# A change to a kernel

A Trainium2 kernel in raw Bass. Each change is traced through the code before it is run; then its result is given, and at the end why.

## The inputs

The reference program's inputs, by name, type and shape:

~~~text
x: float32 [32, 32, 512]
itok_B_0_15: int32 [32]
itok_B_0_23: int32 [32]
itok_B_0_7: int32 [32]
itok_B_8_3872: int32 [32]
L0_cond_weights: float32 [16, 32, 32]
L1_cond_W: float32 [512, 512]
L1_cond_b: float32 [512]
L1_cond_lora_As: float32 [32, 512, 16]
L1_cond_lora_Bs: float32 [32, 16, 512]
L2_cond_W: float32 [512, 512]
L2_cond_Wr: float32 [8, 512]
L2_cond_A: float32 [8, 16, 512]
L2_cond_B: float32 [8, 512, 16]
L3_cond_log_dt: float32 [32]
L3_cond_C: float32 [32, 64, 2]
L3_cond_log_A_real: float32 [32, 64]
L3_cond_A_imag: float32 [32, 64]
L3_cond_D: float32 [32]
~~~

## The kernel

This version passes the check below. Parts that the changes do not touch are left out, as marked.

~~~python
import math
from contextlib import ExitStack
import numpy as np
import concourse.bass as bass
from concourse import mybir
F32 = mybir.dt.float32
F16 = mybir.dt.float16
I32 = mybir.dt.int32
U32 = mybir.dt.uint32
# ... lines 10 to 15 stand in the diff
TWO_PI = 2.0 * math.pi
PI_DOWN = 3.1415925
def cut(value, bits):
# ... lines 19 to 25 left out
def cond_resid_kernel(nc, x, cond, slot, lang, length, W0, W1, b1, lora_A, lora_B,
                      W2, Wr, A2, B2, log_dt, C, log_A_real, A_imag, D, out):
    NB, NH, T = x.shape
    KC = T // P
    R = lora_A.shape[2]
    E = Wr.shape[0]
    N = A_imag.shape[1]
    NTOK = NB * NH
    G0 = P // NH
    NG0 = NB // G0
    GA = P // R
    NGA = NB // GA
    TA = GA * NH
    NT = NTOK // P
    HT = P // NB
    HALF = NTOK // 2
    LB = 32
    LA = T // LB
# ... lines 44 to 46 left out
    KPAD = T + P
    assert 2 * N == P and E * R == P and T == KC * P and E == 8
    kern_dram = nc.dram_tensor("conv_kernels", [NH * 2, KPAD], F16)
    with ExitStack() as ctx:
        def sb(name, shape, dt=F32):
            return ctx.enter_context(nc.sbuf_tensor(name, shape, dt))
        def sem(name):
            return ctx.enter_context(nc.semaphore(name))
        ident = sb("ident", [P, P])
# ... lines 56 to 77 left out
        bias_sb = sb("bias_sb", [P, KC])
# ... lines 79 to 82 left out
        w1t = sb("w1t", [P, 2, KC, T], F16)
        w2t = sb("w2t", [P, 2, KC, T], F16)
        awt = sb("awt", [P, 2, KC, AW], F16)
        b2t = sb("b2t", [P, 2, T], F16)
        la16 = sb("la16", [P, 2, KC, NB, R], F16)
        lb16 = sb("lb16", [P, 2, NGA, T], F16)
        xt16 = sb("xt16", [P, 2, KC, NTOK], F16)
        lora_h = sb("lora_h", [P, NGA, P])
        lora_h16 = sb("lora_h16", [P, 2, NGA, TA], F16)
        x2_sb = sb("x2_sb", [P, 2, NH, NB // 2])
        x2t16 = sb("x2t16", [P, 2, KC, NH, NB], F16)
# ... lines 94 to 97 left out
        w1_nat = wide[0].rearrange("p (k i) -> p k i", k=KC)
        w2_nat = w1_nat
        out_sb = wide[0].rearrange("p (k i) -> p k i", i=T)
        la_sb = wide[1].rearrange("p (b j) -> p b j", b=NB)
        lb_sb = wide[2].rearrange("p (g o) -> p g o", g=NGA)
# ... lines 103 to 111 left out
        K0 += NH * LA
        sin_a = toep_flat[:, K0:K0 + NH * LA].rearrange("p (h a) -> p h a", h=NH)
        K0 += NH * LA
# ... lines 115 to 133 stand in the diff
        zt = sb("zt", [P, 4, NH])
        D_row = sb("D_row", [LA, NH])
        logit = sb("logit", [P, NT, E])
# ... lines 137 to 148 left out
        bank = [ctx.enter_context(nc.psum_tensor(f"bank{i}", [P, 512], F32)) for i in range(8)]
# ... lines 150 to 153 left out
        def add_unit(key, b):
            unit[key] = (b, used[b])
            used[b] += 1
        for g in range(NG0):
            add_unit(("l0", g), (4 + g) % 8)
        add_unit(("z", 0), 4)
        for k in range(KC):
# ... lines 161 to 191 stand in the diff
            b, n = unit[key]
            if n:
                eng.wait_ge(free[b], n)
        def await_unit(eng, key):
            b, n = unit[key]
            eng.wait_ge(full[b], n + 1)
        def await_read(eng, key):
            b, n = unit[key]
            eng.wait_ge(free[b], n + 1)
        def full_of(key):
            return full[unit[key][0]]
        def free_of(key):
            return free[unit[key][0]]
# ... lines 205 to 207 left out
        x_in = [sem(f"x_in{g}") for g in range(NG0)]
        w1_in = sem("w1_in")
        w2_in = sem("w2_in")
        a2_in = sem("a2_in")
        b1_in = sem("b1_in")
        b2_in = sem("b2_in")
        bias_ready = sem("bias_ready")
        s4_in = sem("s4_in")
        c_in = sem("c_in")
        d_in = sem("d_in")
        la_in = [sem(f"la_in{j}") for j in range(NGA)]
        w0_in = [sem(f"w0_in{g}") for g in range(NG0)]
        lb_in = [sem(f"lb_in{j}") for j in range(NGA)]
# ... lines 221 to 224 left out
        lora_zeroed = sem("lora_zeroed")
# ... lines 226 to 228 left out
        chain = sem("dve_chain")
        eye_added1 = sem("eye_added1")
        eye_added2 = sem("eye_added2")
# ... lines 232 to 235 left out
        half_angle = sem("half_angle")
        half_trig = sem("half_trig")
        rates_ready = sem("rates_ready")
        z_ready = sem("z_ready")
        x1_hi = sem("x1_hi")
        x1_ready = sem("x1_ready")
        la_scaled = sem("la_scaled")
        la_hi = sem("la_hi")
        la_ready = sem("la_ready")
# ... lines 245 to 250 stand in the diff
        decay_ready = sem("decay_ready")
        mag_ready = sem("mag_ready")
# ... lines 253 to 259 stand in the diff
        toep_in = [sem(f"toep_in{g}") for g in range(NT)]
        w2_hi = sem("w2_hi")
        a2_hi = sem("a2_hi")
        b2_hi = sem("b2_hi")
        w2_ready = sem("w2_ready")
        x2_hi = sem("x2_hi")
        x2_ready = sem("x2_ready")
# ... lines 267 to 280 left out
        @block.sync
        def _(sp):
            sp.dma_start(cond_bc[:, :], bass.AP(cond.tensor, 0, [[0, P], [1, NB]])).then_inc(cond_in, 16)
# ... lines 284 to 290 stand in the diff
                sp.load(regs, slot_bc[0:1, b0:b0 + GATHER])
                for i, reg in enumerate(regs):
                    row = sp.snap(reg, min_val=0, max_val=lora_A.shape[0] - 1)
# ... lines 294 to 299 stand in the diff
            for g in range(NG0):
                await_unit(sp, ("l0", g))
            sp.dma_start(a2_nat, A2.rearrange("e r i -> (e r) i")).then_inc(a2_in, 16)
            sp.dma_start(wr_nat, Wr).then_inc(a2_in, 16)
            for k in range(KC):
                sp.dma_start(b2_nat[:, k], B2[:, k * P:(k + 1) * P, :].rearrange("e p r -> p e r")).then_inc(b2_in, 16)
            sp.dma_start(D_row[:, :], bass.AP(D.tensor, 0, [[0, LA], [1, NH]])).then_inc(d_in, 16)
            sp.dma_start(ids_i[:, 0:1], lang.rearrange("(b a) -> b a", a=1)).then_inc(ids_in, 16)
            sp.dma_start(ids_i[:, 1:2], length.rearrange("(b a) -> b a", a=1)).then_inc(ids_in, 16)
            sp.wait_ge(k_ready, 1)
            sp.dma_start(kern_rows[:, 0:T].rearrange("(h c) (a b) -> a (h c) b", c=2, b=LB),
                         k16[:, :, :, :].rearrange("a h c b -> a (h c) b")).then_inc(k_put, 16)
            sp.wait_ge(k_put, 16)
            sp.wait_ge(zeros_put, 16)
            for g in range(NT):
                rows = 2 * HT
                src = bass.AP(kern_rows.tensor, g * rows * KPAD, [[1, P], [KPAD, rows], [1, T]])
                sp.dma_start(toep[:, g * HT:(g + 1) * HT, :, :].rearrange("p h c t -> p (h c) t"),
                             src).then_inc(toep_in[g], 16)
            for t in range(NT - 1):
                sp.wait_ge(out_ready, t + 1)
                sp.dma_start(out_rows(t, 0, T), out_sb[:, t % 4, :]).then_inc(out_put[t % 4], 16)
            sp.wait_ge(last_ready, 1)
            sp.dma_start(out_rows(NT - 1, 0, T // 2), out_sb[:, (NT - 1) % 4, 0:T // 2]).then_inc(out_put[4], 16)
# ... lines 324 to 327 left out
        def _(pool):
            count = [0]
            def link(ins):
                count[0] += 1
                ins.then_inc(pool_chain, 1)
                pool.wait_ge(pool_chain, count[0])
# ... lines 334 to 349 left out
            nc.gpsimd.iota(powers_i[:, 0:LB], pattern=[[-1, LB]], base=LB - 1, channel_multiplier=0).then_inc(steps_ready, 1)
            nc.gpsimd.iota(powers_i[:, LB:NL], pattern=[[-LB, LA]], base=T - LB, channel_multiplier=0).then_inc(steps_ready, 1)
# ... lines 352 to 359 left out
            await_read(pool, ("z", 0))
# ... lines 361 to 363 left out
                                    powers[:, :].unsqueeze(1).to_broadcast([P, NH, NL]), ALU.mult).then_inc(decay_ready, 1)
            for j in range(NGA):
                pool.wait_ge(la_hi, j + 1)
# ... lines 367 to 373 stand in the diff
            nc.gpsimd.iota(steps_i, pattern=[[1, T]], base=0, channel_multiplier=0).then_inc(steps_ready, 1)
            link(nc.gpsimd.memset(zeros16[:, :], 0.0))
            pool.dma_start(kern_rows[:, T:], zeros16[:, :]).then_inc(zeros_put, 16)
            for i, (m, n) in enumerate(l1_order[:-1]):
# ... lines 378 to 383 stand in the diff
                    pool.wait_ge(out_put[t % 4], 16 * (t // 4))
                c = slice(T // 2 if t == NT - 1 else 0, T)
                nc.gpsimd.tensor_tensor(out_sb[:, t % 4, c], conv_out[:, t % 2, c], x_sb[:, t, c],
                                        ALU.add).then_inc(out_ready, 1)
        @block.scalar
        def _(act):
            act.dma_start(sX[:, 0:N], log_A_real).then_inc(s4_in, 16)
            act.dma_start(sX[:, N:N + 1], log_dt.rearrange("(h a) -> h a", a=1)).then_inc(s4_in, 16)
            act.dma_start(sAi[:, :], A_imag).then_inc(s4_in, 16)
            act.dma_start(sC[:, :, :], C).then_inc(c_in, 16)
            act.dma_start(b1_nat, b1.rearrange("(k p) -> k p", p=P)).then_inc(b1_in, 16)
            def x1_high(g):
# ... lines 396 to 406 stand in the diff
                nc.scalar.activation(la_sb[:, B, :], la_sb[:, B, :], ACT.Copy, scale=WS).then_inc(la_scaled, 1)
                act.wait_ge(la_scaled, j + 1)
                nc.scalar.activation(la16[:, 0, :, B], la_sb[:, B, :].rearrange("p b (k r) -> p k b r", k=KC),
                                     ACT.Copy).then_inc(la_hi, 1)
            def lb_high(j):
                act.wait_ge(lb_in[j], 16)
                nc.scalar.activation(lb_sb[:, j, :], lb_sb[:, j, :], ACT.Copy, scale=WS).then_inc(lb_scaled, 1)
# ... lines 414 to 426 stand in the diff
            nc.scalar.activation(trig_b[N:P], tab_th[N:P, :, 0:LB], ACT.Sin).then_inc(trig_ready, 1)
            nc.scalar.activation(cos_a, tab_abs[:, :, LB:NL], ACT.Sin, bias=half_pi[:, :],
# ... lines 429 to 436 stand in the diff
                for q in range(2):
                    rows = slice(q * N, (q + 1) * N)
                    ins = nc.scalar.activation(lora_h16[rows, 0, J, q * P:(q + 1) * P], lora_h[rows, J, :], ACT.Copy)
                ins.then_inc(lh_hi, 1)
            def w2t_high(k):
                await_unit(act, ("w2t", k))
                nc.scalar.activation(w2t[:, 0, k, :], ps(("w2t", k))[:, :], ACT.Copy, scale=WS).then_inc(w2_hi, 1)
            def a2_high():
                await_unit(act, ("a2t", 0))
                nc.scalar.activation(awt[:, 0, :, 0:P], ps(("a2t", 0))[:, :].rearrange("p (k n) -> p k n", k=KC),
                                     ACT.Copy, scale=WS).then_inc(a2_hi, 1)
                await_unit(act, ("wrt", 0))
                nc.scalar.activation(awt[:, 0, :, P:AW], ps(("wrt", 0))[:, 0:KC * E].rearrange("p (k n) -> p k n", k=KC),
                                     ACT.Copy, scale=WS).then_inc(a2_hi, 1)
            def b2_high():
                await_unit(act, ("b2t", 0))
                nc.scalar.activation(b2t[:, 0, :], ps(("b2t", 0))[:, :], ACT.Copy, scale=WS).then_inc(b2_hi, 1)
            act.wait_ge(bias_ready, 1)
            for i, (m, n) in enumerate(l1_order):
                await_unit(act, ("l1", (m, n)))
                if i >= 2:
                    act.wait_ge(x2_ready, i - 1)
                nc.scalar.activation(x2_sb[:, i % 2], ps(("l1", (m, n)))[:, :].rearrange("p (b h) -> p h b", h=NH),
                                     ACT.Identity, bias=bias_sb[:, m:m + 1],
                                     scale=1.0 / WS).then_inc(free_of(("l1", (m, n))), 1)
                await_read(act, ("l1", (m, n)))
# ... lines 463 to 468 stand in the diff
                    a2_high()
# ... lines 470 to 475 stand in the diff
            def gh_high(i):
                await_unit(act, ("gt", i))
                nc.scalar.activation(gh16[:, 0, 2 * i:2 * i + 2, :],
                                     ps(("gt", i))[:, 0:2 * P].rearrange("p (t n) -> p t n", t=2), ACT.Copy).then_inc(gt_hi, 1)
            def x3_sum(t):
                await_unit(act, ("l2", t))
                nc.scalar.activation(x_sb[:, t, :], ps(("l2", t))[:, :], ACT.Copy, scale=1.0 / WS).then_inc(free_of(("l2", t)), 1)
            def x3t_high(t):
                await_unit(act, ("x3t", t))
# ... lines 485 to 492 stand in the diff
                    x3t_high(i - 2)
            act.wait_ge(out_ready, NT)
            act.dma_start(out_rows(NT - 1, T // 2, T), out_sb[:, (NT - 1) % 4, T // 2:T]).then_inc(out_put[4], 16)
        @block.vector
        def _(dve):
            count = [0]
            V = nc.vector
            def link(ins):
# ... lines 501 to 507 stand in the diff
                link(V.scalar_tensor_tensor(r, ki, -LN2_HI, src, ALU.mult, ALU.add))
                link(V.scalar_tensor_tensor(r, ki, -LN2_LO, r, ALU.mult, ALU.add))
# ... lines 510 to 515 stand in the diff
            def reduce_angle(th, ki):
                link(V.tensor_scalar(ki, th, 1.0 / TWO_PI, None, ALU.mult))
                for part in (PI_HI, PI_LO):
# ... lines 519 to 526 stand in the diff
                                 w0_mask[:, :].unsqueeze(1).to_broadcast([P, NG0, G0]), ALU.mult))
            link(V.reduce_sum(cond_sum[:, :], cond_own[:, :, :], axis=mybir.AxisListType.X))
# ... lines 529 to 531 left out
            V.scalar_tensor_tensor(w0_index[:, :], cond_sum[:, :], float(NH), lane_mod[:, 0:1].to_broadcast([P, NG0]),
                                   ALU.mult, ALU.add).then_inc(w0_index_ready, 1)
# ... lines 534 to 538 left out
            V.scalar_tensor_tensor(lb_index[:, :], slot_sum[:, :], R * WS / 2.0, lane_mod[:, 1:2].to_broadcast([P, NGA]),
                                   ALU.mult, ALU.add).then_inc(lb_index_ready, 1)
            V.tensor_tensor(half_mask[:, :], lora_mask[:, 0:G0], lora_mask[:, G0:GA], ALU.add).then_inc(half_mask_ready, 1)
            def w0_pair(i):
                G = slice(2 * i, 2 * i + 2)
                dve.wait_ge(w0_in[2 * i], 16)
                dve.wait_ge(w0_in[2 * i + 1], 16)
                for b in range(G0):
                    own = slice(b * NH, (b + 1) * NH)
                    ins = V.tensor_tensor(w0_diag[own, G, own], w0_blocks[own, G, :],
                                          ident[own, own].unsqueeze(1).to_broadcast([NH, 2, NH]), ALU.add)
                ins.then_inc(w0_ready, 1)
            def x1_low(g):
                dve.wait_ge(x1_hi, g + 1)
# ... lines 553 to 562 stand in the diff
            dre, dim = small[:, 3, 0:N], small[:, 4, 0:N]
            V.tensor_scalar(dre, rate, dt, -1.0, ALU.mult, ALU.mult).then_inc(rates_ready, 1)
            V.tensor_scalar(dim, sAi[:, :], dt, None, ALU.mult).then_inc(rates_ready, 1)
            dve.wait_ge(rates_ready, 2)
            for half in range(2):
                V.tensor_copy(zcat[:, 0, half, :], dre).then_inc(z_ready, 1)
                V.tensor_copy(zcat[:, 1, half, :], dim).then_inc(z_ready, 1)
            w0_pair(1)
            ha, hc = small[:, 8, 0:N], small[:, 9, 0:N]
            link(V.tensor_scalar(ha, dim, 0.5, None, ALU.mult))
# ... lines 573 to 602 stand in the diff
            link(V.tensor_tensor(em1, q, p2, ALU.mult))
            link(V.tensor_tensor(em1, em1, e1, ALU.add))
            link(V.tensor_scalar(e1, em1, 1.0, None, ALU.add))
# ... lines 606 to 615 left out
            dve.wait_ge(lora_zeroed, 1)
            def lora_masked(i):
                await_unit(dve, ("la", i))
                J = slice(2 * i, 2 * i + 2)
                V.tensor_tensor(lora_h[:, J, :].rearrange("p j (b h) -> p j b h", b=G0),
                                ps(("la", i))[:, 0:2 * P].rearrange("p (j b h) -> p j b h", j=2, b=G0),
                                half_mask[:, :].unsqueeze(1).unsqueeze(3).to_broadcast([P, 2, G0, NH]),
                                ALU.mult).then_inc(free_of(("la", i)), 1)
            def lora_low(i):
                dve.wait_ge(lh_hi, i + 1)
                J = slice(2 * i, 2 * i + 2)
                for q in range(2):
                    rows, own = slice(q * N, (q + 1) * N), slice(q * P, (q + 1) * P)
                    ins = V.tensor_tensor(lora_h16[rows, 1, J, own], lora_h[rows, J, :], lora_h16[rows, 0, J, own],
                                          ALU.subtract)
                ins.then_inc(lh_ready, 1)
            lora_masked(0)
# ... lines 633 to 638 stand in the diff
            link(V.reciprocal(inv, t0))
            link(V.scalar_tensor_tensor(t0, er, -1.0, rate, ALU.mult, ALU.mult))
# ... lines 641 to 651 left out
            link(V.tensor_tensor(zcat[:, 2, 0, :], t0, t1, ALU.subtract))
            link(V.tensor_tensor(t2, cr, fi, ALU.mult))
            link(V.tensor_tensor(t0, ci, fr, ALU.mult))
# ... lines 655 to 666 stand in the diff
            dve.wait_ge(trig_ready, 4)
            V.tensor_tensor(trig_b, trig_b, tab_mag[:, :, 0:LB], ALU.mult).then_inc(pq_ready, 1)
            link(V.tensor_tensor(cos_a, cos_a,
                                 zt[:, 2, :].unsqueeze(2).to_broadcast([P, NH, LA]), ALU.mult))
            link(V.tensor_tensor(sin_a, sin_a,
# ... lines 672 to 689 stand in the diff
                V.tensor_copy(ids[q * NB:(q + 1) * NB, :], ids_i[:, :]).then_inc(ids_ready, 1)
            link(V.tensor_copy(steps[:, :], steps_i))
# ... lines 692 to 703 stand in the diff
            dve.wait_ge(a2_hi, 2)
            V.scalar_tensor_tensor(awt[:, 1, :, P:AW], ps(("wrt", 0))[:, 0:KC * E].rearrange("p (k n) -> p k n", k=KC), WS,
                                   awt[:, 0, :, P:AW], ALU.mult, ALU.subtract).then_inc(free_of(("wrt", 0)), 1)
# ... lines 707 to 709 left out
            V.tensor_tensor(dst[:, 1], x2_sb[:, (len(l1_order) - 1) % 2], dst[:, 0], ALU.subtract).then_inc(x2_last, 1)
# ... lines 711 to 713 left out
            V.scalar_tensor_tensor(b2t[:, 1, :], ps(("b2t", 0))[:, :], WS, b2t[:, 0, :],
                                   ALU.mult, ALU.subtract).then_inc(free_of(("b2t", 0)), 1)
            def logits(t):
                await_unit(dve, ("aw", t // 2))
                at = (t % 2) * AW
                link(V.scalar_tensor_tensor(logit[:, t, :], ps(("aw", t // 2))[:, at + P:at + AW], 1.0 / WS,
                                            lang_bias[:, :], ALU.mult, ALU.add))
                link(V.max(top_v[:, t, :], logit[:, t, :]))
                link(V.max_index(top_i[:, t, :], top_v[:, t, :], logit[:, t, :]))
            for s in range(2):
# ... lines 724 to 726 left out
                V.tensor_tensor(gdiff[:, S], top_v[:, S, 1], top_v[:, S, 0], ALU.subtract).then_inc(gap_ready, 1)
# ... lines 728 to 737 left out
                for t in range(s * 4, s * 4 + 4):
                    at = (t % 2) * AW
                    ins = V.tensor_tensor(gated_h[:, t, :].rearrange("p (e r) -> p e r", e=E),
                                          ps(("aw", t // 2))[:, at:at + P].rearrange("p (e r) -> p e r", e=E),
                                          gates[:, t, :].unsqueeze(2).to_broadcast([P, E, R]), ALU.mult)
                    if t % 2 == 1:
                        ins.then_inc(free_of(("aw", t // 2)), 1)
            def gh_low(i):
                dve.wait_ge(gt_hi, i + 1)
                V.tensor_tensor(gh16[:, 1, 2 * i:2 * i + 2, :], ps(("gt", i))[:, 0:2 * P].rearrange("p (t n) -> p t n", t=2),
                                gh16[:, 0, 2 * i:2 * i + 2, :], ALU.subtract).then_inc(free_of(("gt", i)), 1)
            def x3t_low(t):
                dve.wait_ge(x3t_hi, t + 1)
                V.tensor_tensor(xt16[:, 1, :, t * P:(t + 1) * P], ps(("x3t", t))[:, :].rearrange("p (k n) -> p k n", k=KC),
                                xt16[:, 0, :, t * P:(t + 1) * P], ALU.subtract).then_inc(free_of(("x3t", t)), 1)
            def mask_conv(t):
                await_unit(dve, ("conv", t))
                if t >= 2:
                    dve.wait_ge(out_ready, t - 1)
# ... lines 757 to 764 stand in the diff
                    mask_conv(i - 3)
            t = NT - 1
            await_read(dve, ("conv", t))
            dve.wait_ge(out_put[t % 4], 16 * (t // 4))
            V.tensor_tensor(out_sb[:, t % 4, 0:T // 2], conv_out[:, t % 2, 0:T // 2], x_sb[:, t, 0:T // 2],
                            ALU.add).then_inc(last_ready, 1)
        @block.tensor
        def _(pe):
            mm = nc.tensor.matmul
            def transposes(key, sources, width, rows=P):
                claim(pe, key)
# ... lines 776 to 781 stand in the diff
                claim(pe, ("l0", g))
                for k in range(KC):
                    last = mm(ps(("l0", g))[:, k * P:(k + 1) * P], x_sb[:, g, k:T:KC], w0_diag[:, g, :],
                              start=True, stop=True)
# ... lines 786 to 795 stand in the diff
                for lhs, rhs in pairs:
                    for a, b in PARTS_USED:
                        last = mm(dst, lhs(a), rhs(b), start=first and i == 0, stop=final and i == n - 1)
                        i += 1
                return last
            def l1_main(m, n):
                key = ("l1", (m, n))
                claim(pe, key)
                M = slice(m * P, (m + 1) * P)
                pairs = [(lambda a, k=k: w1t[:, a, k, M], lambda b, k=k: xt16[:, b, k, n * HALF:(n + 1) * HALF])
                         for k in range(KC)]
                product(ps(key)[:, :], pairs, final=False)
            def l1_lora(m, n):
                key = ("l1", (m, n))
# ... lines 810 to 816 stand in the diff
                    last = product(ps(key)[:, c:c + TA], pairs, first=False, final=(j == (n + 1) * per - 1))
                last.then_inc(full_of(key), 1)
            for g in range(NG0 // 2):
                await_read(pe, ("l0", g))
            for m in range(KC):
                if m == 0:
# ... lines 823 to 828 stand in the diff
                if j % 2 == 0:
                    claim(pe, key)
                c = (j % 2) * P
                for g in range(2 * j, 2 * j + 2):
                    await_read(pe, ("l0", g))
                for k in range(KC):
                    for n, (a, b) in enumerate(PARTS_USED):
                        for q in range(2):
                            b0 = j * GA + q * G0
                            last = mm(ps(key)[q * N:(q + 1) * N, c:c + P],
                                      la16[:, a, k, b0:b0 + G0, :].rearrange("p b r -> p (b r)"),
                                      xt16[:, b, k, b0 * NH:b0 * NH + P], start=(k == 0 and n == 0),
# ... lines 841 to 862 stand in the diff
                for h in range(NH // 2):
                    hh = s * (NH // 2) + h
# ... lines 865 to 875 stand in the diff
            transposes(("b2t", 0), [b2_nat[:, k].rearrange("p e r -> p (e r)") for k in range(KC)], P)
            def x2_part(a, k, t):
                return x2t16[:, a, k, t * HT:(t + 1) * HT, :].rearrange("p h b -> p (h b)")
# ... lines 879 to 898 left out
            def turn_gated(i):
                claim(pe, ("gt", i))
                await_read(pe, ("aw", i))
                transposes(("gt", i), [gated_h[:, 2 * i + n, :] for n in range(2)], P)
            def up(t):
                await_read(pe, ("gt", t // 2))
                product(ps(("l2", t))[:, :], [(lambda a: gh16[:, a, t, :], lambda b: b2t[:, b, :])],
                        first=False).then_inc(full_of(("l2", t)), 1)
            def turn3(t):
                await_read(pe, ("l2", t))
                transposes(("x3t", t), [x_sb[:, t, k * P:(k + 1) * P] for k in range(KC)], P)
            def conv(t):
                key = ("conv", t)
                claim(pe, key)
                await_read(pe, ("x3t", t))
# ... lines 914 to 922 left out
            for key in [("a2t", 0), ("wrt", 0)]:
                await_read(pe, key)
            for t in range(NT // 2):
                down(t)
            for key in [("w2t", k) for k in range(KC)] + [("b2t", 0)]:
                await_read(pe, key)
            main2(0)
            for t in range(NT // 2, NT):
# ... lines 931 to 938 stand in the diff
                    up(i - 1)
                if 2 <= i <= NT + 1:
# ... lines 941 to 962 left out
~~~

## The check

Each version is built for the chip and then run in the instruction-level simulator with its race detector on. The run must end, and the outputs must be finite and agree with the reference within bounds. A version can fail by a data race, a semaphore race, a deadlock, NaN or inf, wrong values, a read of memory that it has not written, or a refusal by the build. The simulator fills memory that was never written with NaN and refuses most reads of bytes that still belong to an earlier tile. The race detector takes semaphore waits and drains, with what follows from them, as order. Queue order serves between TensorE's matmuls and transposes, except in the row-tile case below; on another engine it does not order a compute instruction's write after an earlier compute instruction's read, whatever the distance. It also counts as data races, when nothing orders them, two engines on one PSUM bank and 32-partition quadrant, reads included; two matmuls from different row tiles of one tiling mode into one bank and quadrant; and two Pool instructions in which different Q7 cores both read or both write the same 16 partitions, the cores being counted from each operand's start partition. A wait on an engine's compute instruction covers its earlier compute instructions. Most reads of SBUF or PSUM bytes last written under another tensor's name are refused, padding included.

## Change 1, to the kernel above

~~~diff
--- before.py
+++ after.py
@@ -10,6 +10,7 @@
 ALU = mybir.AluOpType
 ACT = mybir.ActivationFunctionType
 P = 128
+WARM = 24
 GATHER = 8
 WS = 64.0
 PARTS_USED = [(0, 0), (1, 0), (0, 1)]
@@ -115,19 +116,18 @@
         k64 = toep_flat[0:LA, K0:K0 + NH * LB].rearrange("a (h b) -> a h b", h=NH)
         K0 += NH * LB
         k16 = toep_flat[0:LA, K0:K0 + NH * LB].bitcast(F16).rearrange("a (h c b) -> a h c b", h=NH, c=2)
-        x2_flat = x2t16[:, :, :, :, :].rearrange("p c k h b -> p (c k h b)").bitcast(F32)
+        early = w2t[:, :, :, :].rearrange("p c k o -> p (c k o)").bitcast(F32)
         x_flat = x_sb[:, :, :].rearrange("p g t -> p (g t)")
         a2_nat = x_flat[:, 0:T]
         wr_nat = x_flat[0:E, T:2 * T]
         b2_nat = x_flat[:, 2 * T:3 * T].rearrange("p (k e r) -> p k e r", k=KC, e=E)
-        zcat = x2_flat[0:NH, 3 * T:3 * T + 8 * N].rearrange("h (i c n) -> h i c n", i=4, c=2)
-        S0 = 3 * T + 8 * N
+        zcat = b2t[0:NH, :, :].rearrange("h c o -> h (c o)").bitcast(F32).rearrange("h (i c n) -> h i c n", i=4, c=2)
         SLOTS = 21
-        small = x2_flat[0:NH, S0:S0 + SLOTS * (N + 1)].rearrange("h (i n) -> h i n", i=SLOTS)
-        S0 += SLOTS * (N + 1)
-        small_i = x2_flat[0:NH, S0:S0 + 3 * (N + 1)].bitcast(I32).rearrange("h (i n) -> h i n", i=3)
+        small = early[0:NH, 0:SLOTS * (N + 1)].rearrange("h (i n) -> h i n", i=SLOTS)
+        S0 = SLOTS * (N + 1)
+        small_i = early[0:NH, S0:S0 + 3 * (N + 1)].bitcast(I32).rearrange("h (i n) -> h i n", i=3)
         S0 += 3 * (N + 1)
-        b1_nat = x2_flat[0:KC, S0:S0 + P]
+        b1_nat = early[0:KC, S0:S0 + P]
         sC = sb("sC", [NH, N, 2])
         sX = sb("sX", [NH, N + 1])
         sAi = sb("sAi", [NH, N])
@@ -161,31 +161,32 @@
             add_unit(("w1t", k), (5, 6, 7, 4)[k])
         for m in range(KC):
             add_unit(("l1", (m, 0)), m)
+        add_unit(("l1", (0, 1)), 6)
         for i in range(NGA // 2):
             add_unit(("la", i), 4 + i)
-        add_unit(("l1", (0, 1)), 6)
-        add_unit(("z", 1), 7)
-        add_unit(("l1", (1, 1)), 4)
-        add_unit(("w2t", 0), 0)
-        add_unit(("w2t", 1), 1)
-        add_unit(("l1", (2, 1)), 2)
-        add_unit(("k", 0), 7)
+        add_unit(("l1", (1, 1)), 7)
+        add_unit(("w2t", 0), 5)
+        add_unit(("w2t", 1), 4)
+        add_unit(("l1", (2, 1)), 0)
+        add_unit(("z", 1), 6)
+        add_unit(("a2t", 0), 1)
+        add_unit(("wrt", 0), 2)
+        add_unit(("l1", (3, 1)), 3)
+        add_unit(("k", 0), 4)
         add_unit(("k", 1), 5)
-        add_unit(("a2t", 0), 3)
-        add_unit(("wrt", 0), 6)
-        add_unit(("l1", (3, 1)), 0)
-        add_unit(("w2t", 2), 1)
-        add_unit(("w2t", 3), 2)
-        add_unit(("b2t", 0), 3)
+        add_unit(("w2t", 2), 6)
+        add_unit(("w2t", 3), 1)
+        add_unit(("b2t", 0), 2)
         l1_order = [(m, n) for n in range(2) for m in range(KC)]
         for i in range(NT // 2):
-            add_unit(("aw", i), 4 + i)
+            add_unit(("aw", i), (7, 6, 4, 5)[i])
         for t in range(NT):
-            add_unit(("l2", t), t % 4)
-            add_unit(("x3t", t), 5)
-            add_unit(("conv", t), 6 + t % 2)
+            add_unit(("l2", t), (0, 3, 1, 2)[t % 4])
+            add_unit(("x3t", t), 6)
+            add_unit(("conv", t), 4 + t % 2)
         for i in range(NT // 2):
-            add_unit(("gt", i), 4)
+            add_unit(("gt", i), 7)
+        turn_step = [1] + [2 * i for i in range(1, NT // 2)]
         def ps(key):
             return bank[unit[key][0]]
         def claim(eng, key):
@@ -245,6 +246,7 @@
         lb_scaled = sem("lb_scaled")
         lb_hi = sem("lb_hi")
         lb_ready = sem("lb_ready")
+        lb_ready2 = sem("lb_ready2")
         half_mask_ready = sem("half_mask_ready")
         lh_hi = sem("lh_hi")
         lh_ready = sem("lh_ready")
@@ -253,7 +255,8 @@
         angle_ready = sem("angle_ready")
         trig_ready = sem("trig_ready")
         pq_ready = sem("pq_ready")
-        k_scaled = sem("k_scaled")
+        d_added = sem("d_added")
+        k_hi = sem("k_hi")
         k_ready = sem("k_ready")
         k_put = sem("k_put")
         zeros_put = sem("zeros_put")
@@ -284,7 +287,6 @@
             sp.dma_start(slot_bc[:, :], bass.AP(slot.tensor, 0, [[0, P], [1, NB]])).then_inc(slot_in, 16)
             for g in range(NG0):
                 sp.dma_start(x_sb[:, g, :], x[g * G0:(g + 1) * G0].rearrange("b c t -> (b c) t")).then_inc(x_in[g], 16)
-            sp.dma_start(w1_nat[:, :, :], W1.rearrange("(k p) i -> p k i", p=P)).then_inc(w1_in, 16)
             sp.wait_ge(slot_in, 16)
             for b0 in range(0, NB, GATHER):
                 regs = [sp.alloc_register(f"slot{b0 + i}") for i in range(GATHER)]
@@ -294,6 +296,9 @@
                     sp.dma_start(la_sb[:, b0 + i, :],
                                  lora_A[bass.ds(row, 1)].rearrange("s (p k) r -> p (s k r)", p=P)).then_inc(
                                      la_in[(b0 + i) // GA], 16)
+                    if 2 <= b0 + i < 2 + KC:
+                        k = b0 + i - 2
+                        sp.dma_start(w1_nat[:, k, :], W1[k * P:(k + 1) * P, :]).then_inc(w1_in, 16)
             for k in range(KC):
                 await_unit(sp, ("w1t", k))
             sp.dma_start(w2_nat[:, :, :], W2.rearrange("(k p) i -> p k i", p=P)).then_inc(w2_in, 16)
@@ -367,7 +372,7 @@
                 B = slice(j * GA, (j + 1) * GA)
                 nc.gpsimd.tensor_tensor(la16[:, 1, :, B], la_sb[:, B, :].rearrange("p b (k r) -> p k b r", k=KC),
                                         la16[:, 0, :, B], ALU.subtract).then_inc(la_ready, 1)
-            for j in range(NGA):
+            for j in range(NGA // 2):
                 pool.wait_ge(lb_hi, j + 1)
                 nc.gpsimd.tensor_tensor(lb16[:, 1, j, :], lb_sb[:, j, :], lb16[:, 0, j, :],
                                         ALU.subtract).then_inc(lb_ready, 1)
@@ -378,6 +383,13 @@
                 pool.wait_ge(x2_hi, i + 1)
                 dst = x2t16[:, :, m, :, n * (NB // 2):(n + 1) * (NB // 2)]
                 nc.gpsimd.tensor_tensor(dst[:, 1], x2_sb[:, i % 2], dst[:, 0], ALU.subtract).then_inc(x2_ready, 1)
+            pool.wait_ge(d_in, 16)
+            link(nc.gpsimd.tensor_scalar(D_row[:, :], D_row[:, :], ident[0:LA, LA - 1:LA], WS, ALU.mult, ALU.mult))
+            await_read(pool, ("k", 0))
+            await_read(pool, ("k", 1))
+            nc.gpsimd.tensor_tensor(k64[:, :, LB - 1], k64[:, :, LB - 1], D_row[:, :], ALU.add).then_inc(d_added, 1)
+            pool.wait_ge(k_hi, 1)
+            nc.gpsimd.tensor_tensor(k16[:, :, 1, :], k64[:, :, :], k16[:, :, 0, :], ALU.subtract).then_inc(k_ready, 1)
             for t in range(NT):
                 await_read(pool, ("conv", t))
                 if t >= 4:
@@ -396,11 +408,13 @@
                 await_unit(act, ("l0", g))
                 nc.scalar.activation(xt16[:, 0, :, g * P:(g + 1) * P],
                                      ps(("l0", g))[:, :].rearrange("p (k n) -> p k n", k=KC), ACT.Copy).then_inc(x1_hi, 1)
-            for g in range(NG0):
+            for g in range(NG0 - 2):
                 x1_high(g)
             for k in range(KC):
                 await_unit(act, ("w1t", k))
                 nc.scalar.activation(w1t[:, 0, k, :], ps(("w1t", k))[:, :], ACT.Copy, scale=WS).then_inc(w1t_hi, 1)
+            for g in range(NG0 - 2, NG0):
+                x1_high(g)
             def la_high(j):
                 act.wait_ge(la_in[j], 16 * GA)
                 B = slice(j * GA, (j + 1) * GA)
@@ -414,13 +428,15 @@
                 act.wait_ge(lb_scaled, j + 1)
                 nc.scalar.activation(lb16[:, 0, j, :], lb_sb[:, j, :], ACT.Copy).then_inc(lb_hi, 1)
             la_high(0)
+            for j in range(NGA):
+                lb_high(j)
             act.wait_ge(decay_ready, 2)
             nc.scalar.activation(tab_mag, tab_mag, ACT.Exp).then_inc(mag_ready, 1)
             la_high(1)
-            la_high(2)
             act.wait_ge(half_angle, 2)
             nc.scalar.activation(small[:, 10, 0:N], small[:, 8, 0:N], ACT.Sin).then_inc(half_trig, 1)
             nc.scalar.activation(small[:, 11, 0:N], small[:, 9, 0:N], ACT.Sin).then_inc(half_trig, 1)
+            la_high(2)
             act.wait_ge(angle_ready, 2)
             nc.scalar.activation(trig_b[0:N], tab_abs[0:N, :, 0:LB], ACT.Sin, bias=half_pi[0:N, :],
                                  scale=-1.0).then_inc(trig_ready, 1)
@@ -429,8 +445,6 @@
                                  scale=-1.0).then_inc(trig_ready, 1)
             nc.scalar.activation(sin_a, tab_th[:, :, LB:NL], ACT.Sin).then_inc(trig_ready, 1)
             la_high(3)
-            for j in range(NGA):
-                lb_high(j)
             for i in range(NGA // 2):
                 J = slice(2 * i, 2 * i + 2)
                 await_read(act, ("la", i))
@@ -463,6 +477,7 @@
                 nc.scalar.activation(x2t16[:, 0, m, :, n * (NB // 2):(n + 1) * (NB // 2)], x2_sb[:, i % 2],
                                      ACT.Copy).then_inc(x2_hi, 1)
                 if (m, n) == (1, 1):
+                    act.wait_ge(z_ready, 5)
                     w2t_high(0)
                     w2t_high(1)
                 if (m, n) == (2, 1):
@@ -470,6 +485,13 @@
             w2t_high(2)
             w2t_high(3)
             b2_high()
+            HH = NH // 2
+            for s in range(2):
+                await_unit(act, ("k", s))
+                nc.scalar.activation(k64[:, s * HH:(s + 1) * HH, :].rearrange("a h b -> a (h b)"), ps(("k", s))[0:LA, :],
+                                     ACT.Copy, scale=WS).then_inc(free_of(("k", s)), 1)
+            act.wait_ge(d_added, 1)
+            nc.scalar.activation(k16[:, :, 0, :], k64[:, :, :], ACT.Copy).then_inc(k_hi, 1)
             for s in range(2):
                 act.wait_ge(gap_ready, s + 1)
                 nc.scalar.activation(gexp[:, s * 4:s * 4 + 4], gdiff[:, s * 4:s * 4 + 4], ACT.Exp).then_inc(gexp_ready, 1)
@@ -485,8 +507,8 @@
                 nc.scalar.activation(xt16[:, 0, :, t * P:(t + 1) * P],
                                      ps(("x3t", t))[:, :].rearrange("p (k n) -> p k n", k=KC), ACT.Copy).then_inc(x3t_hi, 1)
             for i in range(1, NT + 2):
-                if i < NT and i % 2 == 1:
-                    gh_high(i // 2)
+                if i in turn_step:
+                    gh_high(turn_step.index(i))
                 if i <= NT:
                     x3_sum(i - 1)
                 if i >= 2:
@@ -501,7 +523,7 @@
                 count[0] += 1
                 ins.then_inc(chain, 1)
                 dve.wait_ge(chain, count[0])
-            def exp_parts(src, w, slot0, islot):
+            def exp_parts(src, w, slot0, islot, between=None):
                 ki, p2 = small_i[:, islot, 0:w], small_i[:, islot + 1, 0:w]
                 r, q = small[:, slot0, 0:w], small[:, slot0 + 1, 0:w]
                 link(V.tensor_scalar(ki, src, 1.0 / math.log(2.0), None, ALU.mult))
@@ -510,6 +532,8 @@
                 link(V.tensor_scalar(q, r, 1.0 / math.factorial(EXP_TERMS), None, ALU.mult))
                 for n in range(EXP_TERMS - 1, 0, -1):
                     link(V.scalar_tensor_tensor(q, q, 1.0 / math.factorial(n), r, ALU.add, ALU.mult))
+                if between:
+                    between()
                 link(V.tensor_scalar(p2, ki, 127.0, 0.0, ALU.add, ALU.max))
                 link(V.tensor_scalar(p2, p2, 23, None, ALU.logical_shift_left))
                 return q, p2.bitcast(F32)
@@ -519,8 +543,8 @@
                     link(V.scalar_tensor_tensor(th, ki, -part, th, ALU.mult, ALU.add))
                 link(V.tensor_scalar(th, th, PI_DOWN, -PI_DOWN, ALU.min, ALU.max))
             V.memset(half_pi[:, :], math.pi / 2)
+            V.memset(lora_h16[:, :, :, :], 0.0).then_inc(lora_zeroed, 1)
             V.memset(w0_diag[:, :, :], 0.0).then_inc(w0_zeroed, 1)
-            V.memset(lora_h16[:, :, :, :], 0.0).then_inc(lora_zeroed, 1)
             dve.wait_ge(cond_in, 16)
             dve.wait_ge(consts, 1)
             link(V.tensor_tensor(cond_own[:, :, :], cond_bc[:, :].rearrange("p (g b) -> p g b", g=NG0),
@@ -553,10 +577,9 @@
                 V.tensor_tensor(xt16[:, 1, :, g * P:(g + 1) * P], ps(("l0", g))[:, :].rearrange("p (k n) -> p k n", k=KC),
                                 xt16[:, 0, :, g * P:(g + 1) * P], ALU.subtract).then_inc(free_of(("l0", g)), 1)
             dve.wait_ge(s4_in, 16 * 3)
-            q, p2 = exp_parts(sX[:, :], N + 1, 0, 0)
             dve.wait_ge(consts, 3)
             dve.wait_ge(w0_zeroed, 1)
-            w0_pair(0)
+            q, p2 = exp_parts(sX[:, :], N + 1, 0, 0, between=lambda: w0_pair(0))
             rates = small[:, 2, :]
             link(V.scalar_tensor_tensor(rates, q, 1.0, p2, ALU.add, ALU.mult))
             rate, dt = small[:, 2, 0:N], small[:, 2, N:N + 1]
@@ -573,30 +596,34 @@
             reduce_angle(ha, small_i[:, 2, 0:N])
             x1_low(0)
             w0_pair(2)
-            link(V.tensor_scalar(hc, ha, -1.0, None, ALU.mult))
-            link(V.tensor_tensor(hc, hc, ha, ALU.min))
-            V.tensor_scalar(hc, hc, math.pi / 2, None, ALU.add).then_inc(half_angle, 2)
             x1_low(1)
             x1_low(2)
             w0_pair(3)
             x1_low(3)
-            x1_low(4)
-            await_unit(dve, ("z", 0))
-            V.tensor_copy(zt[:, 0:2, :].rearrange("p a h -> p (a h)"), ps(("z", 0))[:, 0:2 * NH]).then_inc(free_of(("z", 0)), 1)
-            x1_low(5)
-            dve.wait_ge(w1_in, 16)
+            dve.wait_ge(w1_in, 16 * KC)
             for k in range(KC):
                 d = w1_nat[:, k, k * P:(k + 1) * P]
                 V.tensor_tensor(d, d, ident[:, :], ALU.add).then_inc(eye_added1, 1)
-            x1_low(6)
-            x1_low(7)
+            x1_low(4)
+            await_unit(dve, ("z", 0))
+            V.tensor_copy(bias_sb[:, :], ps(("z", 0))[:, 2 * NH:2 * NH + KC]).then_inc(bias_ready, 1)
+            V.tensor_copy(zt[:, 0:2, :].rearrange("p a h -> p (a h)"), ps(("z", 0))[:, 0:2 * NH]).then_inc(free_of(("z", 0)), 1)
+            x1_low(5)
+            link(V.tensor_scalar(hc, ha, -1.0, None, ALU.mult))
+            link(V.tensor_tensor(hc, hc, ha, ALU.min))
+            V.tensor_scalar(hc, hc, math.pi / 2, None, ALU.add).then_inc(half_angle, 2)
             for k in range(KC):
                 dve.wait_ge(w1t_hi, k + 1)
                 V.scalar_tensor_tensor(w1t[:, 1, k, :], ps(("w1t", k))[:, :], WS, w1t[:, 0, k, :],
                                        ALU.mult, ALU.subtract).then_inc(free_of(("w1t", k)), 1)
+            x1_low(6)
+            x1_low(7)
             dve.wait_ge(decay_ready, 1)
             reduce_angle(tab_th, tab_ki)
             V.scalar_tensor_tensor(tab_abs, tab_th, -1.0, tab_th, ALU.mult, ALU.max).then_inc(angle_ready, 2)
+            for j in range(NGA // 2, NGA):
+                dve.wait_ge(lb_hi, j + 1)
+                V.tensor_tensor(lb16[:, 1, j, :], lb_sb[:, j, :], lb16[:, 0, j, :], ALU.subtract).then_inc(lb_ready2, 1)
             q, p2 = exp_parts(dre, N, 5, 0)
             em1, e1 = small[:, 7, 0:N], small[:, 12, 0:N]
             link(V.tensor_scalar(e1, p2, -1.0, None, ALU.add))
@@ -633,6 +660,10 @@
             lora_masked(1)
             lora_low(0)
             lora_low(1)
+            dve.wait_ge(w2_in, 16)
+            for k in range(KC):
+                d = w2_nat[:, k, k * P:(k + 1) * P]
+                V.tensor_tensor(d, d, ident[:, :], ALU.add).then_inc(eye_added2, 1)
             link(V.tensor_tensor(t0, rate, rate, ALU.mult))
             link(V.tensor_tensor(t1, sAi[:, :], sAi[:, :], ALU.mult))
             link(V.tensor_tensor(t0, t0, t1, ALU.add))
@@ -655,12 +686,7 @@
             link(V.scalar_tensor_tensor(zcat[:, 2, 1, :], t2, -1.0, t0, ALU.mult, ALU.subtract))
             link(V.tensor_copy(zcat[:, 3, 0, :], zcat[:, 2, 1, :]))
             V.tensor_scalar(zcat[:, 3, 1, :], zcat[:, 2, 0, :], -1.0, None, ALU.mult).then_inc(z_ready, 1)
-            dve.wait_ge(w2_in, 16)
-            for k in range(KC):
-                d = w2_nat[:, k, k * P:(k + 1) * P]
-                V.tensor_tensor(d, d, ident[:, :], ALU.add).then_inc(eye_added2, 1)
             await_unit(dve, ("z", 1))
-            V.tensor_copy(bias_sb[:, :], ps(("z", 1))[:, 2 * NH:2 * NH + KC]).then_inc(bias_ready, 1)
             V.tensor_copy(zt[:, 2:4, :].rearrange("p a h -> p (a h)"), ps(("z", 1))[:, 0:2 * NH]).then_inc(free_of(("z", 1)), 1)
             await_read(dve, ("z", 1))
             dve.wait_ge(mag_ready, 1)
@@ -672,18 +698,12 @@
                                  zt[:, 3, :].unsqueeze(2).to_broadcast([P, NH, LA]), ALU.mult))
             link(V.tensor_tensor(cos_a, cos_a, sin_a, ALU.add))
             V.tensor_tensor(cos_a, cos_a, tab_mag[:, :, LB:NL], ALU.mult).then_inc(pq_ready, 1)
-            HH = NH // 2
-            for s in range(2):
-                await_unit(dve, ("k", s))
-                V.tensor_scalar(k64[:, s * HH:(s + 1) * HH, :].rearrange("a h b -> a (h b)"), ps(("k", s))[0:LA, :], WS,
-                                None, ALU.mult).then_inc(free_of(("k", s)), 1)
-            dve.wait_ge(d_in, 16)
-            await_read(dve, ("k", 0))
-            await_read(dve, ("k", 1))
-            link(V.tensor_scalar(D_row[:, :], D_row[:, :], ident[0:LA, LA - 1:LA], WS, ALU.mult, ALU.mult))
-            link(V.tensor_tensor(k64[:, :, LB - 1], k64[:, :, LB - 1], D_row[:, :], ALU.add))
-            link(V.tensor_copy(k16[:, :, 0, :], k64[:, :, :]))
-            V.tensor_tensor(k16[:, :, 1, :], k64[:, :, :], k16[:, :, 0, :], ALU.subtract).then_inc(k_ready, 1)
+            def w2t_low(k):
+                dve.wait_ge(w2_hi, k + 1)
+                V.scalar_tensor_tensor(w2t[:, 1, k, :], ps(("w2t", k))[:, :], WS, w2t[:, 0, k, :],
+                                       ALU.mult, ALU.subtract).then_inc(free_of(("w2t", k)), 1)
+            w2t_low(0)
+            w2t_low(1)
             dve.wait_ge(ids_in, 16 * 2)
             dve.wait_ge(steps_ready, 4)
             for q in range(HT):
@@ -692,12 +712,6 @@
             dve.wait_ge(ids_ready, HT)
             V.tensor_scalar(conv_mask[:, :], steps[:, :], ids[:, 1:2], 1.0 / WS, ALU.is_lt, ALU.mult)
             V.tensor_scalar(lang_bias[:, :], steps[:, 0:E], ids[:, 0:1], 5.0, ALU.is_equal, ALU.mult)
-            def w2t_low(k):
-                dve.wait_ge(w2_hi, k + 1)
-                V.scalar_tensor_tensor(w2t[:, 1, k, :], ps(("w2t", k))[:, :], WS, w2t[:, 0, k, :],
-                                       ALU.mult, ALU.subtract).then_inc(free_of(("w2t", k)), 1)
-            w2t_low(0)
-            w2t_low(1)
             dve.wait_ge(a2_hi, 1)
             V.scalar_tensor_tensor(awt[:, 1, :, 0:P], ps(("a2t", 0))[:, :].rearrange("p (k n) -> p k n", k=KC), WS,
                                    awt[:, 0, :, 0:P], ALU.mult, ALU.subtract).then_inc(free_of(("a2t", 0)), 1)
@@ -757,8 +771,8 @@
                 V.tensor_tensor(conv_out[:, t % 2, :], ps(("conv", t))[:, T - 1::-1], conv_mask[:, :],
                                 ALU.mult).then_inc(free_of(("conv", t)), 1)
             for i in range(1, NT + 3):
-                if i < NT and i % 2 == 1:
-                    gh_low(i // 2)
+                if i in turn_step:
+                    gh_low(turn_step.index(i))
                 if 2 <= i < NT + 2:
                     x3t_low(i - 2)
                 if i >= 3:
@@ -776,6 +790,14 @@
                 for i, src in enumerate(sources):
                     last = nc.tensor.transpose(ps(key)[:, i * width:(i + 1) * width], src, ident[0:rows, 0:rows])
                 last.then_inc(full_of(key), 1)
+            pe.wait_ge(lora_zeroed, 1)
+            for _ in range(WARM):
+                mm(bank[3][:, :], lora_h16[:, 0, 0, 0:P], lora_h16[:, 0, 0:2, :].rearrange("p j n -> p (j n)"),
+                   start=True, stop=True)
+            def turn_w1():
+                pe.wait_ge(eye_added1, KC)
+                for k in range(KC):
+                    transposes(("w1t", k), [w1_nat[:, m, k:T:KC] for m in range(KC)], P)
             for g in range(NG0):
                 pe.wait_ge(w0_ready, g // 2 + 1)
                 pe.wait_ge(x_in[g], 16)
@@ -786,10 +808,11 @@
                 last.then_inc(full_of(("l0", g)), 1)
                 if g == NG0 - 3:
                     pe.wait_ge(z_ready, 4)
+                    pe.wait_ge(b1_in, 16)
+                    claim(pe, ("z", 0))
+                    nc.tensor.transpose(ps(("z", 0))[:, 2 * NH:2 * NH + KC], b1_nat, ident[0:KC, 0:KC])
                     transposes(("z", 0), [zcat[:, i].rearrange("h c n -> h (c n)") for i in range(2)], NH, NH)
-            pe.wait_ge(eye_added1, KC)
-            for k in range(KC):
-                transposes(("w1t", k), [w1_nat[:, m, k:T:KC] for m in range(KC)], P)
+                    turn_w1()
             def product(dst, pairs, first=True, final=True):
                 n = len(pairs) * len(PARTS_USED)
                 i = 0
@@ -810,7 +833,10 @@
                 M = slice(m * P, (m + 1) * P)
                 per = HALF // TA
                 for j in range(n * per, (n + 1) * per):
-                    pe.wait_ge(lb_ready, j + 1)
+                    if j < NGA // 2:
+                        pe.wait_ge(lb_ready, j + 1)
+                    else:
+                        pe.wait_ge(lb_ready2, j + 1 - NGA // 2)
                     pe.wait_ge(lh_ready, j // 2 + 1)
                     c = (j - n * per) * TA
                     pairs = [(lambda a: lb16[:, a, j, M], lambda b: lora_h16[:, b, j, :])]
@@ -823,6 +849,7 @@
                     for k in range(KC):
                         await_read(pe, ("w1t", k))
                 l1_main(m, 0)
+            l1_main(0, 1)
             for j in range(NGA):
                 key = ("la", j // 2)
                 pe.wait_ge(la_ready, j + 1)
@@ -841,22 +868,23 @@
                                       stop=(k == KC - 1 and n == 2))
                 if j % 2 == 1:
                     last.then_inc(full_of(key), 1)
-            l1_main(0, 1)
+            l1_main(1, 1)
             for m in range(KC):
                 l1_lora(m, 0)
             l1_lora(0, 1)
-            pe.wait_ge(z_ready, 5)
-            pe.wait_ge(b1_in, 16)
-            claim(pe, ("z", 1))
-            nc.tensor.transpose(ps(("z", 1))[:, 2 * NH:2 * NH + KC], b1_nat, ident[0:KC, 0:KC])
-            transposes(("z", 1), [zcat[:, i].rearrange("h c n -> h (c n)") for i in range(2, 4)], NH, NH)
-            l1_main(1, 1)
             l1_lora(1, 1)
             pe.wait_ge(eye_added2, KC)
             for k in range(2):
                 transposes(("w2t", k), [w2_nat[:, m, k * P:(k + 1) * P] for m in range(KC)], P)
             l1_main(2, 1)
             l1_lora(2, 1)
+            pe.wait_ge(z_ready, 5)
+            transposes(("z", 1), [zcat[:, i].rearrange("h c n -> h (c n)") for i in range(2, 4)], NH, NH)
+            pe.wait_ge(a2_in, 32)
+            transposes(("a2t", 0), [a2_nat[:, k * P:(k + 1) * P] for k in range(KC)], P)
+            transposes(("wrt", 0), [wr_nat[:, k * P:(k + 1) * P] for k in range(KC)], E, E)
+            l1_main(3, 1)
+            l1_lora(3, 1)
             pe.wait_ge(pq_ready, 2)
             for s in range(2):
                 claim(pe, ("k", s))
@@ -865,11 +893,6 @@
                     last = mm(ps(("k", s))[0:LA, h * LB:(h + 1) * LB], cos_a[:, hh, :], trig_b[:, hh, :],
                               start=True, stop=True)
                 last.then_inc(full_of(("k", s)), 1)
-            pe.wait_ge(a2_in, 32)
-            transposes(("a2t", 0), [a2_nat[:, k * P:(k + 1) * P] for k in range(KC)], P)
-            transposes(("wrt", 0), [wr_nat[:, k * P:(k + 1) * P] for k in range(KC)], E, E)
-            l1_main(3, 1)
-            l1_lora(3, 1)
             for k in range(2, KC):
                 transposes(("w2t", k), [w2_nat[:, m, k * P:(k + 1) * P] for m in range(KC)], P)
             pe.wait_ge(b2_in, 16 * KC)
@@ -931,8 +954,8 @@
                 down(t)
             main2(1)
             for i in range(1, NT + 3):
-                if i < NT and i % 2 == 1:
-                    turn_gated(i // 2)
+                if i in turn_step:
+                    turn_gated(turn_step.index(i))
                 if i + 1 < NT:
                     main2(i + 1)
                 if i <= NT:
~~~

### Trace

1. Hunks in order.
 - `WARM = 24` is added.
 - `early` views `w2t` and holds `small`, `small_i`, `b1_nat`. `zcat` moves to `b2t`.
 - The bank map is redrawn and `turn_step` added.
 - Semaphores `lb_ready2`, `d_added`, `k_hi` come in; `k_scaled` goes.
 - SP splits W1 into KC DMAs inside the slot loop.
 - Pool does `lb16` low for j 0,1 only and takes over D and `k16` low.
 - ACT reorders `x1_high`, `la_high`, `lb_high`, adds `z_ready` 5, and evacuates k.
 - DVE moves `w0_pair(0)`, the eye adds, `hc`, bias, the `lb16` low part for j 2,3, and `w2t_low`.
 - PE gets warm matmuls, b1 within z0, `turn_w1` inside the l0 loop, an earlier `l1_main(0, 1)`, and later z1 and k.

2. Sizes. The index expressions fit T=512, KC=4, N=64, NH=NB=32, NG0=NT=8, NGA=4, TA=256, LA=16. `early` has 2·4·512/2 = 2048 words. `small` takes 1365, `small_i` 195 (to 1560), `b1_nat` 128 (to 1688). `zcat` needs 8·64 = 512 words and `b2t` has exactly 512. Both fit, and the bytes stay under the names `w2t` and `b2t`.

3. Are scratch bytes in `w2t` overwritten early? ACT writes words 0..511 in `w2t_high(0)` and `w2t_high(1)` after `act.wait_ge(z_ready, 5)`. That increment sits on DVE's last `zcat` write, after every printed read of `small`, and covers earlier DVE work. ACT's own Sin reads of slots 8 and 9 precede DVE's use of their results, so the same wait returns that order. DVE's `w2t_low` waits on `w2_hi`, hence transitively on `z_ready` 5. `b1_nat` (words 1560..1687, inside `w2t_low(2)`'s bytes) is read by PE before z0 fills, and DVE awaits z0. This aliasing is ordered.

4. `zcat` in `b2t`: `b2_high` awaits `("b2t", 0)`, whose transposes follow z1's on PE. A wait on a PE instruction covers earlier ones, so the last `zcat` read is over.

5. Bank table, as (unit, n).
 - Bank 4: l0_0, z0, w1t3, la0, w2t1, k0 (5), aw2 (6), conv even (7..).
 - Bank 5: l0_1, w1t0, la1, w2t0 (3), k1 (4), aw3 (5), conv odd (6..).
 - Bank 6: l0_2, w1t1, l1(0,1) (2), z1 (3), w2t2 (4), aw1 (5), x3t (6..).
 - Bank 7: l0_3, w1t2, l1(1,1) (2), aw0 (3), gt (4..).
 - Bank 0: l0_4, l1(0,0), l1(2,1) (2), l2.
 - Bank 1: l0_5, l1(1,0), a2t, w2t3, l2.
 - Bank 2: l0_6, l1(2,0), wrt, b2t, l2.
 - Bank 3: l0_7, l1(3,0), l1(3,1), l2.

 PE's issue order agrees with each list, and each unit whose release is printed frees once.

6. Warm matmuls: stationary 128 columns, moving 2·256 = 512, into bank 3 with `start=True`. `lora_h16` is zeroed first (`pe.wait_ge(lora_zeroed, 1)`). Bank 3's next user is l0_7, also PE, whose `start=True` clears the bits. ACT's later write of `lora_h16` follows `await_read` of la, which comes after these reads.

7. `l1_main(0, 1)` now precedes the la loop, where `await_read(pe, ("l0", g))` covered g = 4..7. It reads `xt16` tokens 512..1023, written by `x1_low(4..7)` and their high halves. Is anything left to wait? `l1_main(m, 0)` claims banks 0..3 with n = 1, and unit 0 there is l0_4..l0_7. `eng.wait_ge(free[b], n)` therefore waits on exactly those four subtracts, each after its `x1_hi`. The lost wait is replaced by the claims.

8. Start-up cycle? PE at g=5 needs `z_ready` 4, b1, free[4] ≥ 1 (`x1_low(0)`), then `eye_added1` 4. DVE gives that after `x1_low(3)`, `w0_pair(3)` and `w1_in` 64. All four W1 DMAs (b0+i = 2..5) increment `w1_in`, and only the full 64 is waited for. w1t3 needs free[4] ≥ 2, the `zt` copy, preceded by `x1_low(4)`; ACT has `x1_high(0..5)` before w1t. Then `w1t_hi` 1..4 serves DVE, PE issues l0_6 and l0_7, and ACT and DVE both take g=6,7 last. The orders match.

9. Bias: two DVE reads of bank 4, the second incrementing `free`, which covers the first. PE's w1t3 cannot enter before it. Columns 64:68 for b1 do not overlap 0:64.

10. la and lb: `lb_high(0..3)` needs only `lb_in` and its own chain. Pool takes `lb_hi` 1,2 after la; DVE takes 3,4 after `angle_ready`, with no dependence on la. PE waits `lb_ready` 1,2 and `lb_ready2` 1,2, so each semaphore has one incrementing engine. Lines issuing the lb loads and defining `steps_i` are left out, so their placement is undecided.

11. Middle. ACT at i=5 waits for `z_ready` 5. DVE needs la (PE runs it before l1 lora), `half_trig`, and `w2_in`, which SP issues after w1t; none needs ACT past i=5. z1 claims free[6] ≥ 3, released by ACT at i=4. a2t, wrt, l1(3,1) need i=1,2,3. k0 needs `w2t_low(1)` and k1 `w2t_low(0)`, both now before the ids block, with `w2_hi` 2 already given at i=5. w2t2 needs z1 read. The chain is acyclic.

12. k: ACT writes `k64` from banks 4 and 5. Pool waits for free[4] ≥ 6 and free[5] ≥ 5, adds D, raises `d_added`; ACT copies to `k16` high, raises `k_hi`; Pool subtracts, raises `k_ready`. `D_row` has `d_in` and a `link`. Pool's operands are all SBUF and start at partition 0. `ident` is Pool's own, and the later `link` on the `zeros16` memset covers its write. Does SP's toep DMA overwrite live tables? `k_ready` follows `k_hi`, hence ACT's k reads, PE's matmuls and DVE's `pq_ready`. Those reads are ended.

13. Tail: `turn_step` = [1,2,4,6]. up(2) at i=3 needs gt1, turned at 2; up(4) at 5 needs gt2, turned at 4; up(6) at 7 needs gt3, turned at 6. ACT and DVE use the same list. gt1's claim, free[7] ≥ 5, is `gh_low(0)` from i=1. aw2 and aw3 need the k reads, which ACT does before `gap_ready`. l2 banks 0,3,1,2 hold no other unit then; x3t (6) follows aw1, conv (4, 5) follow aw2, aw3.

14. Weighing: no printed fault. The riskiest access is `l1_main(0, 1)` reading `xt16` tokens 512 and up, closed by `eng.wait_ge(free[b], n)` in the claims of banks 0..3; next is `w2t` scratch, closed by `act.wait_ge(z_ready, 5)`. Remaining doubt lies in left-out aliases. The forecast is that this version passes.

Verdict before the run: it passes the check (chance of passing: 86 in 100).

### Result

The version passed the check.

## Why change 1 passed

A near version failed with a data race:

~~~text
RaceCondition: Single-core race (core 0)
WRITE(x2t16) without proper synchronization with prior op READ(x2t16) which is DVE instruction #116, but this WRITE is only synchronized with DVE instructions through #105.
Prior Instruction I-870 : DVE TensorScalarPtr wait:S[dve_chain]>=55 out=[dt.float32@x2t16_set+2893:[[4096, 32], [1, 64]]] in=[dt.float32@x2t16_set+3088:[[4096, 32], [1, 64]], -1, dt.float32@x2t16_set+2178:[[4096, 32], [1, 64]]] op0=AluOpType.mult reverse0=False op1=AluOpType.mult reverse1=False apply_transpose=False is_tensor_scalar_addr=False is_scalar_tensor_tensor=True is_tensor_tensor_scan=False negate_second_output=False  update:S[dve_chain]++1
[cut]
~~~

From that version to this one:

~~~diff
--- before.py
+++ after.py
@@ -117,17 +117,16 @@
         K0 += NH * LB
         k16 = toep_flat[0:LA, K0:K0 + NH * LB].bitcast(F16).rearrange("a (h c b) -> a h c b", h=NH, c=2)
-        x2_flat = x2t16[:, :, :, :, :].rearrange("p c k h b -> p (c k h b)").bitcast(F32)
+        early = w2t[:, :, :, :].rearrange("p c k o -> p (c k o)").bitcast(F32)
         x_flat = x_sb[:, :, :].rearrange("p g t -> p (g t)")
         a2_nat = x_flat[:, 0:T]
         wr_nat = x_flat[0:E, T:2 * T]
         b2_nat = x_flat[:, 2 * T:3 * T].rearrange("p (k e r) -> p k e r", k=KC, e=E)
-        zcat = x2_flat[0:NH, 3 * T:3 * T + 8 * N].rearrange("h (i c n) -> h i c n", i=4, c=2)
-        S0 = 3 * T + 8 * N
+        zcat = b2t[0:NH, :, :].rearrange("h c o -> h (c o)").bitcast(F32).rearrange("h (i c n) -> h i c n", i=4, c=2)
         SLOTS = 21
-        small = x2_flat[0:NH, S0:S0 + SLOTS * (N + 1)].rearrange("h (i n) -> h i n", i=SLOTS)
-        S0 += SLOTS * (N + 1)
-        small_i = x2_flat[0:NH, S0:S0 + 3 * (N + 1)].bitcast(I32).rearrange("h (i n) -> h i n", i=3)
+        small = early[0:NH, 0:SLOTS * (N + 1)].rearrange("h (i n) -> h i n", i=SLOTS)
+        S0 = SLOTS * (N + 1)
+        small_i = early[0:NH, S0:S0 + 3 * (N + 1)].bitcast(I32).rearrange("h (i n) -> h i n", i=3)
         S0 += 3 * (N + 1)
-        b1_nat = x2_flat[0:KC, S0:S0 + P]
+        b1_nat = early[0:KC, S0:S0 + P]
         sC = sb("sC", [NH, N, 2])
         sX = sb("sX", [NH, N + 1])
@@ -479,4 +478,5 @@
                                      ACT.Copy).then_inc(x2_hi, 1)
                 if (m, n) == (1, 1):
+                    act.wait_ge(z_ready, 5)
                     w2t_high(0)
                     w2t_high(1)
~~~

The riskiest point is scratch whose guard moved. In the starting kernel the `bias_ready` copy came after `await_unit(dve, ("z", 1))`, so `act.wait_ge(bias_ready, 1)` kept every write of `x2t16` behind the last DVE read of `small`. Change 1 copies the bias from z0 instead, so that wait no longer covers the z1 arithmetic.

The near version has the scratch still in `x2t16`. Its message names I-870. Scratch starts at word 2048 there, with slots of 65 words: offsets 2893, 3088 and 2178 are slots 13, 16 and 2, which fits `link(V.scalar_tensor_tensor(t0, er, -1.0, rate, ALU.mult, ALU.mult))`. The writer is not named. Those words lie in the low half of `x2t16`, so it is likely Pool's `nc.gpsimd.tensor_tensor(dst[:, 1], ...)`. It is covered only through DVE #105, and the read is #116.

The passing version puts `small` in `w2t` and `zcat` in `b2t`, and adds `act.wait_ge(z_ready, 5)` before `w2t_high(0)`. The fifth `z_ready` increment sits on the last `zcat` write, after the printed reads of `small`. Moving the scratch without that wait was not run. The deciding rule comes from the check and the message: a write must be ordered after another engine's earlier read by a wait that covers it.

On a chip. No chip run of this version is shown, and a pass in the simulator leaves that open.

The trace in hindsight. The forecast was right. Step 3 decided it: `act.wait_ge(z_ready, 5)` orders `w2t_high` after the scratch reads, and `w2t_low` follows through `w2_hi`. Step 4 does the same for `zcat`. Step 14 ranks this access second, behind `l1_main(0, 1)`; the near run shows that the scratch was the live risk.

Recounted: 1365, 1560 and 1688 words, the 512 words of `zcat`, the unit numbers in all eight banks, `w1_in` 64, `free` 6 and 5, and the `turn_step` list. 

In step 12 the claim that `ident` is ready on Pool rests partly on left-out lines, as does step 10 on the placing of the lb loads. The pass settles both for the simulator.

To carry over. When a change moves the instruction that raises a semaphore earlier, list the scratch buffers that the old wait protected by the way, and check that each overwriter still waits for the last scratch read.
